# A change to a kernel

A Trainium2 kernel in raw Bass. Each change is traced through the code before it is run; then its result is given, and at the end why.

## The inputs

From the reference program:

~~~python
kernel_name = 'mk_hybrid_d1_jaxref_r4_8c7cec'
~~~

The reference program's inputs, by name, type and shape:

~~~text
L0_attn_a_x: float32 [4, 1024, 256]
L0_attn_a_Wd_q_w: float32 [256, 128]
L0_attn_a_Wd_q_b: float32 [128]
L0_attn_a_Wu_q_w: float32 [128, 256]
L0_attn_a_Wu_q_b: float32 [256]
L0_attn_a_Wq_r_w: float32 [128, 256]
L0_attn_a_Wq_r_b: float32 [256]
L0_attn_a_Wk_r_w: float32 [256, 256]
L0_attn_a_Wk_r_b: float32 [256]
L0_attn_a_Wd_kv_w: float32 [256, 128]
L0_attn_a_Wd_kv_b: float32 [128]
L0_attn_a_Wu_k_w: float32 [128, 256]
L0_attn_a_Wu_k_b: float32 [256]
L0_attn_a_Wu_v_w: float32 [128, 256]
L0_attn_a_Wu_v_b: float32 [256]
L0_attn_a_Wo_w: float32 [256, 256]
L0_attn_a_Wo_b: float32 [256]
L0_attn_b_W_x: float32 [256, 256]
L0_attn_b_W_z: float32 [256, 256]
L0_attn_b_W_params: float32 [96, 256]
L0_attn_b_conv_w: float32 [256, 1, 4]
L0_attn_b_W_dt: float32 [256, 64]
L0_attn_b_b_dt: float32 [256]
L0_attn_b_A_log: float32 [256, 16]
L0_attn_b_D_param: float32 [256]
L0_attn_b_W_out: float32 [256, 256]
L0_ffn_W_fc: float32 [1024, 256]
L0_ffn_W_proj: float32 [256, 1024]
~~~

## The kernel

This version passes the check below. Parts that the changes do not touch are left out, as marked.

~~~python
import numpy as np
from contextlib import ExitStack
import concourse.bass as bass
from concourse import mybir
F32 = mybir.dt.float32
BF16 = mybir.dt.bfloat16
I32 = mybir.dt.int32
ALU = mybir.AluOpType
ACT = mybir.ActivationFunctionType
AX_X = mybir.AxisListType.X
P = 128
B, S, D = 4, 1024, 256
# ... lines 13 to 15 left out
TPB = S // TW
# ... lines 17 to 20 left out
G = 4
NG = H // G
QT = S // P
# ... lines 24 to 27 left out
NS = 16
# ... lines 29 to 40 left out
            found[-1][2] += 1
        else:
            found.append([row, part, 1])
    return found
Q_RUNS, K_RUNS = runs_of(Q_PARTS), runs_of(K_PARTS)
STACK_LOAD = 16 * (len(K_RUNS) + 2 * len(Q_RUNS))
LIF_STEPS, BETA, THRESHOLD = 5, 0.9, 1.0
def spike_thresholds():
    f = np.float32
    def spikes(y):
        mem, count = f(0), 0
        for _ in range(LIF_STEPS):
            reset = f(mem - f(THRESHOLD) > 0)
            mem = f(f(f(f(BETA) * mem) + y) - f(reset * f(THRESHOLD)))
            count += int(mem - f(THRESHOLD) > 0)
        return count
    found = []
    for k in range(1, LIF_STEPS + 1):
        low, high = (int(np.array(v, f).view(np.int32)) for v in (0.0, 64.0))
        while high - low > 1:
            mid = (low + high) // 2
            if spikes(np.array(mid, np.int32).view(f)[()]) >= k:
                high = mid
            else:
                low = mid
        found.append(float(np.array(low, np.int32).view(f)))
    return found
THETA = spike_thresholds()
def by_itself(eng, waited):
    eng.sem_inc(waited, 1)
class Mem:
    def __init__(self, nc, ctx):
        self.nc, self.ctx = nc, ctx
        self.numbers = []
    def sb(self, name, shape, dt=F32, side=None):
        return self.ctx.enter_context(self.nc.sbuf_tensor(name, shape, dt, side=side))
    def bank(self, name):
        return self.ctx.enter_context(self.nc.psum_tensor(name, [P, TW], F32))
    def sem(self, name):
        sem = self.ctx.enter_context(self.nc.semaphore(name))
        self.numbers.append(sem.num)
        return sem
# ... lines 83 to 93 stand in the diff
    with ExitStack() as ctx:
        m = Mem(nc, ctx)
        ident, row_max, neg_max, neg_rest, neg_parts = (
            begun[n] for n in ("ident", "row_max", "neg_max", "neg_rest", "neg_parts"))
        norm = TokenNorm(m, x, ident, "_p")
        cosT = m.sb("cosT", [P, S])
        sinT = m.sb("sinT", [P, S])
        wdq = m.sb("wdq", [P, DC, LAT])
        wdkv = m.sb("wdkv", [P, DC, LAT])
        wq = m.sb("wq", [P, 2, D])
        wkc = m.sb("wkc", [P, D])
        wkr = m.sb("wkr", [P, DC, D])
        wv = m.sb("wv", [P, D])
        bv, bo, wo = m.sb("bv", [P, DC]), m.sb("bo", [P, D]), m.sb("wo_p", [P, DC, D])
        bv_wide = m.sb("bv_wide", [P, DC, P])
        bcol = m.sb("bcol", [P, 2 + 4 * SIDES])
        xn = m.sb("xn", [P, 2, DC, TW])
        ct = m.sb("ct", [P, 2, TW])
        rot = m.sb("rot", [P, SIDES, 4, TW])
        full = m.sb("full", [P, CHUNKS, TW])
        rest = m.sb("rest", [P, CHUNKS, TW])
        parts = m.sb("parts", [P, CHUNKS, 3, TW], BF16)
        tr_bank = [m.bank(f"tr_bank{c}") for c in range(DC)]
        bias_bank, lat_bank = m.bank("bias_bank"), m.bank("lat_bank")
        comp_banks, rot_banks = (ctx.enter_context(nc.psum_tensor(n, [P, DC, TW], F32)) for n in ("comp_banks", "rot_banks"))
        comp_bank, rot_bank = ([banks[:, c] for c in range(DC)] for banks in (comp_banks, rot_banks))
        ident_in, consts_in = m.sem("ident_in"), m.sem("consts_in")
        x_in = [m.sem("x_in0"), m.sem("x_in1")]
        bias_in, wide, bias_made, bias_kept = m.sem("bias_in"), m.sem("wide"), m.sem("bias_made"), m.sem("bias_kept")
        proj_ready, latent_kept, rotated = m.sem("proj_ready"), m.sem("latent_kept"), m.sem("rotated")
        summed, high_kept, mid_kept = m.sem("summed"), m.sem("high_kept"), m.sem("mid_kept")
        rest_ready, low_kept, v_kept = m.sem("rest_ready"), m.sem("low_kept"), m.sem("v_kept")
        stack_in, neg_in = m.sem("first_stack_in"), m.sem("first_neg_in")
        unit_ready, unit_max, top_ready, turned, neg_ready, neg_split, ones_set = (
            m.sem(n) for n in ("unit_ready", "unit_max", "top_ready", "first_turned", "first_neg", "first_split", "first_ones"))
        parts_out = [m.sem(f"parts_out{u}") for u in range(CHUNKS)]
        loads = [(wkr[:], io["Wk_r"].rearrange("(c p) n -> p c n", p=P)),
                 (wdkv[:], io["Wd_kv"].rearrange("(c p) n -> p c n", p=P)),
                 (wdq[:], io["Wd_q"].rearrange("(c p) n -> p c n", p=P)),
                 (bcol[:], io["bcol_attn"]), (cosT[:], io["cos"]), (sinT[:], io["sin"]),
                 (wq[:, 0, :], io["Wu_q"]), (wq[:, 1, :], io["Wq_r"]),
                 (wkc[:], io["Wu_k"]), (wv[:], io["Wu_v"])]
        bias_loads = [(bv[:], io["bv"]), (bo[:], io["bo"].partition_broadcast(P)),
                      (wo[:], io["Wo"].rearrange("(c p) n -> p c n", p=P))]
        CONSTS = 16 * len(loads)
        x_dram = io["x"].rearrange("b (i j p) d -> (b i) p j d", j=TW // P, p=P)
        KV, ROT_K, Q, V, COMP_K, ROT_Q, COMP_Q = 0, 1, 3, 4, 6, 8, 10
        UNITS = 12
# ... lines 142 to 147 stand in the diff
            return (1 - side) * DC
        @block.sync
        def _(sp):
            def load_x(t):
                if t >= 2:
                    sp.wait_ge(norm.scaled, BLOCKS * (t - 1))
                sp.dma_start(x[:, BLOCKS * t:BLOCKS * t + BLOCKS], x_dram[t]).then_inc(x_in[t % 2], 16)
            load_x(0)
            sp.dma_start(ident[:], io["ident"]).then_inc(ident_in, 16)
            for dst, src in loads[:4]:
                sp.dma_start(dst, src).then_inc(consts_in, 16)
            load_x(1)
            for dst, src in loads[4:]:
                sp.dma_start(dst, src).then_inc(consts_in, 16)
            load_x(2)
            for dst, src in bias_loads:
                sp.dma_start(dst, src).then_inc(bias_in, 16)
            for t in range(NT):
                b, half = t // TPB, t % TPB
                if t + 3 < NT:
                    load_x(t + 3)
                if t == TPB + 1:
                    for u in range(CHUNKS):
                        sp.wait_ge(parts_out[u], OUT * TPB)
                    for g in range(2):
                        load_stack(sp, split_scr, begun[f"qs{g}"], begun[f"ks{g}"], g, stack_in)
                for u in range(CHUNKS):
                    sp.wait_ge(low_kept, t * CHUNKS + u + 1)
                    side, c = 1 - u // DC, u % DC
                    for n in range(NG):
                        sp.dma_start(split_scr[(side * B + b) * NG + n, :, c * (HD // 2):(c + 1) * (HD // 2), :,
                                               half * TW:(half + 1) * TW].rearrange("s i j t -> (i j) s t"),
                                     parts[n * (P // NG):(n + 1) * (P // NG), u]).then_inc(parts_out[u], 16)
            sp.wait_ge(neg_split, 4)
            for part in range(3):
                sp.dma_start(begun["qs0"][SROWS + part:SROWS + part + 1, 0], neg_parts[:, 0, part, :]).then_inc(neg_in, 16)
            sp.wait_ge(stack_in, 2 * STACK_LOAD)
            sp.wait_ge(bias_in, 48)
            for u in range(CHUNKS):
                sp.wait_ge(parts_out[u], OUT * NT)
            sp.wait_ge(neg_in, 48)
        @block.gpsimd
        def _(pool):
            norm.start_pool(nc)
            pool.wait_ge(norm.set, 1)
            for g in range(2):
                nc.gpsimd.memset(begun[f"ks{g}"][SROWS:MROWS], 1.0).then_inc(ones_set, 1)
                pool.wait_ge(ones_set, g + 1)
# ... lines 196 to 211 left out
            nc.gpsimd.tensor_copy(neg_parts[:, 0, 0], neg_max[:, 0]).then_inc(neg_split, 1)
            pool.wait_ge(neg_split, 1)
            nc.gpsimd.tensor_tensor(neg_rest[:, 0], neg_max[:, 0], neg_parts[:, 0, 0], ALU.subtract).then_inc(neg_split, 1)
# ... lines 215 to 220 left out
        def _(pe):
# ... lines 222 to 226 left out
            def latent(t, u):
                if u == 0:
                    pe.wait_ge(latent_kept, t * 2 + 1)
                elif t:
# ... lines 231 to 236 left out
                    cols = slice(c * P, (c + 1) * P)
                    if side == 1:
                        if t:
                            pe.wait_ge(rotated, (t - 1) * SIDES * ROTS + ROTS + 2 * c + 2)
                        for k in range(DC):
                            mm = nc.tensor.matmul(rot_bank[c], wkr[:, k, cols], xn[:, t % 2, k],
                                                  start=(k == 0), stop=(k == DC - 1))
                    else:
                        pe.wait_ge(latent_kept, t * 2 + 2)
                        pe.wait_ge(rotated, t * SIDES * ROTS + 2 * c + 2)
                        mm = nc.tensor.matmul(rot_bank[c], wq[:, 1, cols], ct[:, 0], start=True, stop=True)
                    mm.then_inc(proj_ready, 1)
            def compact(t, side):
                for c in range(DC):
                    cols = slice(c * P, (c + 1) * P)
                    if side == 0 or t:
                        pe.wait_ge(summed, t * CHUNKS + (1 - side) * DC - DC + c + 1)
                    mm = nc.tensor.matmul(comp_bank[c], wkc[:, cols] if side == 1 else wq[:, 0, cols], ct[:, side],
                                          start=True, stop=True)
                    mm.then_inc(proj_ready, 1)
            def values(t):
                pe.wait_ge(latent_kept, t * 2 + 1)
                pe.wait_ge(norm.kept, t * DC + DC)
                for pair in range(2):
                    for j in range(2):
                        tok = slice((2 * pair + j) * P, (2 * pair + j + 1) * P)
                        mm = nc.tensor.matmul(tr_bank[pair][:, j * D:(j + 1) * D], ct[:, 1, tok], wv[:], start=True, stop=True)
                    mm.then_inc(proj_ready, 1)
            turn(0)
            pe.wait_ge(consts_in, CONSTS)
            for t in range(NT):
                pe.wait_ge(norm.kept, t * DC + DC)
                latent(t, 1)
                rotary(t, 1)
                latent(t, 0)
                values(t)
                compact(t, 1)
                if t + 1 < NT:
                    turn(t + 1)
                rotary(t, 0)
                compact(t, 0)
            pe.wait_ge(wide, 1)
            for c in range(DC):
# ... lines 280 to 286 stand in the diff
                elif n == 1:
                    pe.wait_ge(summed, NT * CHUNKS)
                else:
                    pe.wait_ge(unit_max, n - 1)
                for kh in range(2):
                    mm = nc.tensor.matmul(max_banks[n % 2][:, kh], begun["qs0"][0:SROWS, half, j, qt * P:(qt + 1) * P],
                                          begun["ks0"][0:SROWS, j, kh * TW:(kh + 1) * TW], start=True, stop=True)
                mm.then_inc(unit_ready, 1)
                if n == PAIRS // 2 + 2:
                    pe.wait_ge(v_kept, NT * 2)
                    pe.wait_ge(top_ready, 1)
                    nc.tensor.transpose(tr_bank[0][0:PAIRS // 2, 0:P], row_max[:, 0], ident[:]).then_inc(turned, 1)
        @block.scalar
        def _(act):
            nc.scalar.preload_act_table_set("natural_log_exp_and_others")
            def keep_xn(t):
                norm.keep(nc, act, t, tr_bank, lambda c: xn[:, t % 2, c])
            def keep_v(t):
                b, half = t // TPB, t % TPB
                for pair in range(2):
                    act.wait_ge(proj_ready, t * UNITS + V + pair + 1)
                    j = half * 4 + 2 * pair
                    nc.scalar.activation(vT[:, b * NG:(b + 1) * NG, j:j + 2, :].rearrange("p g j n -> p j g n"),
                                         tr_bank[pair][:].rearrange("p (j g n) -> p j g n", j=2, g=NG), ACT.Copy)\
                        .then_inc(v_kept, 1)
            def keep_latent(t, u):
                act.wait_ge(proj_ready, t * UNITS + (Q if u == 0 else KV) + 1)
                nc.scalar.activation(ct[:, u], lat_bank[:], ACT.Identity, bias=bcol[:, u:u + 1])\
                    .then_inc(latent_kept, 1)
            def high(t, side):
                for u in (parts_of(side), parts_of(side) + 1):
                    act.wait_ge(summed, t * CHUNKS + u + 1)
                    act.wait_ge(parts_out[u], OUT * t)
                    nc.scalar.activation(parts[:, u, 0], full[:, u], ACT.Copy).then_inc(high_kept, 1)
            def middle(t, side):
                for u in (parts_of(side), parts_of(side) + 1):
                    act.wait_ge(rest_ready, t * CHUNKS + u + 1)
                    nc.scalar.activation(parts[:, u, 1], rest[:, u], ACT.Copy).then_inc(mid_kept, 1)
            norm.guess(nc, act, 0)
            norm.scale(nc, act, 0, 0)
            norm.guess(nc, act, 1)
            keep_xn(0)
# ... lines 329 to 349 left out
        def _(dve):
# ... lines 351 to 353 left out
            def rotate(t, side):
                half = t % TPB
                bias = bcol[:, 2 + 4 * side:4 + 4 * side]
                cos, sin = (table[:, half * TW:(half + 1) * TW] for table in (cosT, sinT))
                r = rot[:, 1 - side]
                if t:
                    dve.wait_ge(summed, (t - 1) * CHUNKS + parts_of(side) + DC)
                for c, tables in enumerate(((cos, sin), (sin, cos))):
                    dve.wait_ge(proj_ready, t * UNITS + (ROT_K if side == 1 else ROT_Q) + c + 1)
                    for i, table in enumerate(tables):
                        nc.vector.scalar_tensor_tensor(r[:, 2 * c + i], rot_bank[c], bias[:, c:c + 1], table,
                                                       ALU.add, ALU.mult).then_inc(rotated, 1)
            def join(t, side):
                n = t * SIDES * ROTS + (1 - side) * ROTS
                bias = bcol[:, 4 + 4 * side:6 + 4 * side]
                r = rot[:, 1 - side]
                for c in range(DC):
                    dve.wait_ge(proj_ready, t * UNITS + (COMP_K if side == 1 else COMP_Q) + c + 1)
                    dve.wait_ge(rotated, n + (1 if c == 0 else 4))
                    nc.vector.scalar_tensor_tensor(comp_bank[c], comp_bank[c], bias[:, c:c + 1], r[:, 3 * c],
                                                   ALU.add, ALU.add).then_inc(rotated, 1)
                for c in range(DC):
                    u = parts_of(side) + c
                    dve.wait_ge(rotated, n + 5 + c)
                    if t:
                        dve.wait_ge(rest_ready, (t - 1) * CHUNKS + u + 1)
                        dve.wait_ge(high_kept, (t - 1) * CHUNKS + u + 1)
                    nc.vector.tensor_tensor(full[:, u], comp_bank[c], r[:, 2 - c], ALU.subtract if c == 0 else ALU.add)\
                        .then_inc(summed, 1)
            for t in range(2):
                statistics(t)
                norm.finish(nc, dve, t)
            dve.wait_ge(consts_in, CONSTS)
            for t in range(NT):
                rotate(t, 1)
                if t + 2 < NT:
                    statistics(t + 2)
                join(t, 1)
                if t + 2 < NT:
                    norm.finish(nc, dve, t + 2)
                rotate(t, 0)
                join(t, 0)
                if t == 0:
                    dve.wait_ge(bias_in, 48)
                    for c in range(DC):
                        ins = nc.vector.tensor_copy(bv_wide[:, c], bv[:, c:c + 1].to_broadcast([P, P]))
# ... lines 400 to 410 stand in the diff
                if n == PAIRS // 2 + 3:
# ... lines 412 to 418 stand in the diff
    for row, part, n in K_RUNS:
        eng.dma_start(k[row * HD:(row + n) * HD], k_in[part * HD:(part + n) * HD]).then_inc(done, 16)
    for row, part, n in Q_RUNS:
        for h in range(2):
            eng.dma_start(q[row * HD:(row + n) * HD, h], q_in[part * HD:(part + n) * HD, :, h * TW:(h + 1) * TW])\
                .then_inc(done, 16)
LOADED = 3
def early_heads(m):
    return {n: m.sb(n, shape, dt, side="right") for n, shape, dt in (
        ("recip_heads", [3 * H, B, S], BF16), ("o_in", [P, LOADED, DC, TW], F32), ("wo", [P, DC, D], F32),
        ("head_rows", [3 * H, D], F32), ("head_parts", [3 * H, D], BF16))}
def load_heads(sp, by_rows, o_in, t, done):
    b, half = t // TPB, t % TPB
    for c in range(DC):
        sp.dma_start(o_in[:, t % LOADED, c, :],
                     by_rows[b * H + c * (H // DC):b * H + (c + 1) * (H // DC), 0:HD, half * TW:(half + 1) * TW])\
            .then_inc(done, 16)
def split_recips(nc, dve, sums, parts, done):
    nc.vector.reciprocal(sums[:], sums[:]).then_inc(done, 1)
    dve.wait_ge(done, 1)
    nc.vector.tensor_copy(parts[:, 0], sums[:]).then_inc(done, 1)
    dve.wait_ge(done, 2)
    nc.vector.tensor_tensor(sums[:], sums[:], parts[:, 0], ALU.subtract).then_inc(done, 1)
    dve.wait_ge(done, 3)
    nc.vector.tensor_copy(parts[:, 1], sums[:]).then_inc(done, 1)
    dve.wait_ge(done, 4)
    nc.vector.tensor_tensor(parts[:, 2], sums[:], parts[:, 1], ALU.subtract).then_inc(done, 1)
def attend(nc, io, x, vT, split_scr, begun, o_scr, recip_scr, early, done_with):
    NGT = B * NG
    UNITS = G * QT * 2
# ... lines 449 to 462 stand in the diff
        EARLY = (B - 1) * H
        sums = m.sb("early_sums", [2 * EARLY, TW])
        recip_parts = m.sb("early_parts", [2 * EARLY, 3, TW], BF16)
        max_bank = [m.bank(f"max_bank{i}") for i in range(MB)]
        score_bank = [m.ctx.enter_context(nc.psum_tensor(f"score_bank{i}", [P, 2, TW], F32)) for i in range(2)]
        o_bank = m.bank("o_bank")
        ones_set, v_set = m.sem("ones_set"), m.sem("v_set")
        stack_in = [m.sem(f"stack_in{i}") for i in range(3)]
        max_ready, reduced, row_max_ready = m.sem("max_ready"), m.sem("reduced"), m.sem("row_max_ready")
        turned, neg_ready, neg_split = m.sem("turned"), m.sem("neg_ready"), m.sem("neg_split")
        max_rows_in = [m.sem(f"max_rows_in{i}") for i in range(2)]
        scores_ready, probs_ready, pv_done = m.sem("scores_ready"), m.sem("probs_ready"), m.sem("pv_done")
        o_kept = m.sem("o_kept")
        o_out = [m.sem(f"o_out{i}") for i in range(2)]
        sums_in, recip_split, recips_out, recips_in, early_in = (
            m.sem(n) for n in ("early_sums_in", "early_split", "early_out", "early_back", "early_heads"))
        by_rows = o_scr.rearrange("g (j r) t -> (g j) r t", r=2 * HD)
        pool_waited = m.sem("pool_waited_attend")
        recip_heads, o_in, head_rows, head_parts = (early[n] for n in ("recip_heads", "o_in", "head_rows", "head_parts"))
# ... lines 482 to 488 stand in the diff
                    body(it * 3 + r, r, it, True)
            body(NGT - 1, (NGT - 1) % 3, (NGT - 1) // 3, False)
        @block.sync
        def _(sp):
            sp.sem_clear(done_with)
            for h in range(2):
                sp.sem_inc(max_rows_in[h], 64 if h == 0 else 16)
                sp.sem_inc(o_out[h], 16)
            def load(g, r):
                load_stack(sp, split_scr, qs[r], ks[r], g, stack_in[r])
            def max_rows(g, r, h):
                sp.wait_ge(neg_split, g * 8 + 4 * h + 12)
                for part in range(3):
                    sp.dma_start(qs[r][SROWS + part:SROWS + part + 1, h], neg_parts[:, h, part, :]).then_inc(max_rows_in[h], 16)
            def o_to_dram(g, h):
                sp.wait_ge(o_kept, g * 2 + h + 3)
                sp.dma_start(o_scr[bass.ds(g, 1), :, h * TW:(h + 1) * TW].rearrange("a p t -> (a p) t"), o_sb[:, h])\
                    .then_inc(o_out[h], 16)
            def early_batches():
                for h in range(2):
                    sp.wait_ge(o_out[h], 16 * (NGT - 1) + 16)
                sp.dma_start(sums[:], by_rows[0:EARLY, HD, :].rearrange("g (h t) -> g h t", t=TW)).then_inc(sums_in, 16)
                for t in range(LOADED):
                    load_heads(sp, by_rows, o_in, t, early_in)
                for part in range(3):
                    sp.dma_start(head_rows[part * H:(part + 1) * H], io["head_of"]).then_inc(head_in, 16)
                sp.dma_start(early["wo"][:], io["Wo"].rearrange("(c p) n -> p c n", p=P)).then_inc(head_in, 16)
                sp.wait_ge(recip_split, 5)
                sp.dma_start(recip_scr[:, 0:EARLY].rearrange("s g (h t) -> (g h) s t", t=TW), recip_parts[:])\
                    .then_inc(recips_out, 16)
                sp.wait_ge(recips_out, 16)
                for part in range(3):
                    sp.dma_start(recip_heads[part * H:(part + 1) * H, 0:B - 1],
                                 recip_scr[part, 0:EARLY].rearrange("(b h) t -> h b t", h=H)).then_inc(recips_in, 16)
            def body(g, r, with_next=True, with_load=True):
                max_rows(g, r, 1)
                if with_load:
                    sp.wait_ge(scores_ready, g * 2 * STEPS + 1)
                    load(g + 2, (r + 2) % 3)
                if with_next:
                    max_rows(g + 1, (r + 1) % 3, 0)
                else:
# ... lines 531 to 533 left out
            for g in range(2):
                sp.sem_inc(stack_in[g], STACK_LOAD)
# ... lines 536 to 546 left out
        def _(pool):
            pool.sem_inc(neg_split, 12)
            nc.gpsimd.memset(vg[0][:, :, :, HD:], 1.0).then_inc(ones_set, 1)
            pool.wait_ge(ones_set, 1)
            def v_of(g, r):
                pool.wait_ge(pv_done, g * STEPS + STEPS)
                by_itself(pool, pool_waited)
                nc.gpsimd.tensor_copy(vg[r][:, :, :, 0:HD], vT[:, bass.ds(g, 1), :, :]
                                      .rearrange("p a k (j i) -> p (a k) j i", i=HD)).then_inc(v_set, 1)
            def split(g, h):
                n = g * 8 + 4 * h + 8
                pool.wait_ge(neg_ready, g * 2 + h + 1)
                pool.wait_ge(max_rows_in[h], g * 48 + 16)
                by_itself(pool, pool_waited)
                nc.gpsimd.tensor_copy(neg_parts[:, h, 0], neg_max[:, h]).then_inc(neg_split, 1)
                pool.wait_ge(neg_split, n + 1)
                nc.gpsimd.tensor_tensor(neg_rest[:, h], neg_max[:, h], neg_parts[:, h, 0], ALU.subtract)\
                    .then_inc(neg_split, 1)
                pool.wait_ge(neg_split, n + 2)
                by_itself(pool, pool_waited)
                nc.gpsimd.tensor_copy(neg_parts[:, h, 1], neg_rest[:, h]).then_inc(neg_split, 1)
                pool.wait_ge(neg_split, n + 3)
                nc.gpsimd.tensor_tensor(neg_parts[:, h, 2], neg_rest[:, h], neg_parts[:, h, 1], ALU.subtract)\
                    .then_inc(neg_split, 1)
            def add_biases(g):
                part = x[:, bass.ds(g * (T // P // NGT), T // P // NGT)]
                nc.gpsimd.tensor_tensor(part, part, begun["b_row"][:].unsqueeze(1).to_broadcast([P, T // P // NGT, D]), ALU.add)\
                    .then_inc(biased, 1)
            def body(g, r, it, with_next):
                split(g, 1)
                if with_next:
                    v_of(g + 1, (r + 1) % 3)
                    split(g + 1, 0)
                add_biases(g)
            v_of(0, 0)
            pool.wait_ge(v_set, 1)
            for i in (1, 2):
                nc.gpsimd.memset(vg[i][:, :, :, HD:], 1.0).then_inc(ones_set, 1)
                pool.wait_ge(ones_set, i + 1)
            nc.gpsimd.memset(ks[2][SROWS:MROWS], 1.0).then_inc(ones_set, 1)
            pool.wait_ge(ones_set, 4)
            groups(pool, body)
            pool.wait_ge(head_in, 16 * 4)
            nc.gpsimd.tensor_copy(head_parts[:], head_rows[:]).then_inc(head_set, 1)
        @block.tensor
# ... lines 592 to 598 stand in the diff
                pe.wait_ge(reduced, g * UNITS + a + 1)
                nc.tensor.matmul(max_bank[(r + a) % MB][:], qs[r][0:SROWS, half, j, qt * P:(qt + 1) * P],
                                 ks[r][0:SROWS, j, kh * TW:(kh + 1) * TW], start=True, stop=True)\
                    .then_inc(max_ready, 1)
            def turn(g, h, bank):
                pe.wait_ge(row_max_ready, g * 2 + h + 1)
                nc.tensor.transpose(bank[0:HU // 2, 0:P], row_max[:, h], ident[:]).then_inc(turned, 1)
            def scores(g, r, s, pair):
                pe.wait_ge(probs_ready, g * 2 * STEPS + 2 * s + pair + 1)
                qh, kt = s // QT, s % QT
                for j in (2 * pair, 2 * pair + 1):
                    mm = nc.tensor.matmul(score_bank[pair][:, j % 2], ks[r][0:MROWS, j, kt * P:(kt + 1) * P],
                                          qs[r][0:MROWS, qh, j, :], start=True, stop=True)
                mm.then_inc(scores_ready, 1)
            def body(g, r, it, with_next):
                for s in range(STEPS):
                    if s % QT == 0:
# ... lines 616 to 641 stand in the diff
                qh, kt = s // QT, s % QT
                if s == 0:
                    pe.wait_ge(v_set, g + 1)
                    pe.wait_ge(ones_set, 3)
                if kt == 0:
                    pe.wait_ge(o_kept, g * 2 + qh + 2)
                pe.wait_ge(probs_ready, g * 2 * STEPS + 2 * s + 4)
                for j in range(G):
# ... lines 650 to 656 stand in the diff
            act.sem_inc(probs_ready, 2)
            def body(g, r, it, with_next):
                for s in range(STEPS):
                    act.wait_ge(pv_done, g * STEPS + (3 * STEPS + s - 1))
                    for pair in range(2):
                        act.wait_ge(scores_ready, g * 2 * STEPS + 2 * s + pair + 2)
                        nc.scalar.activation(probs[:, s % 2, 2 * pair:2 * pair + 2], score_bank[pair][:], ACT.Exp,
                                             scale=SOFTMAX_SCALE).then_inc(probs_ready, 1)
# ... lines 665 to 672 stand in the diff
                dve.wait_ge(max_ready, g * UNITS + a + 1)
                nc.vector.tensor_reduce(mx[:, a // HU, a % HU:a % HU + 1], max_bank[(r + a) % MB][:], AX_X, ALU.max)\
                    .then_inc(reduced, 1)
            def both_halves(g, h):
                dve.wait_ge(reduced, g * UNITS + (h + 1) * HU + MB)
                nc.vector.tensor_reduce(row_max[:, h], mx[:, h].rearrange("p (u k) -> p u k", k=2), AX_X, ALU.max)\
                    .then_inc(row_max_ready, 1)
            def negate(g, h, bank):
                dve.wait_ge(turned, g * 2 + h + 1)
                dve.wait_ge(neg_split, g * 8 + 4 * h + 4)
                nc.vector.tensor_scalar(neg_max[:, h], bank[0:HU // 2, 0:P], -1.0, None, ALU.mult)\
                    .then_inc(neg_ready, 1)
            def keep_o(g, qh):
                dve.wait_ge(pv_done, g * STEPS + (3 * STEPS + (qh + 1) * QT))
                dve.wait_ge(o_out[qh], g * 16 + 16)
                nc.vector.tensor_copy(o_sb[:, qh], o_bank[:]).then_inc(o_kept, 1)
            def body(g, r, it, with_next):
                for s in range(STEPS):
                    for i in range(4):
                        if i == 3 and s == TURN_NOW:
                            negate(g, 1, turn_bank(r, s))
                        if i == 3 and s == TURN_NEXT and with_next:
                            negate(g + 1, 0, turn_bank(r, s))
                        if i == 3 and s == 0 and r > 0:
# ... lines 697 to 711 stand in the diff
class TokenNorm:
    def __init__(self, m, x, ident, tag, scaled_x=None):
        self.x, self.ident = x, ident
        self.stats, self.moments = m.sb("stats" + tag, [P, BLOCKS, 6]), m.sb("moments" + tag, [P, BLOCKS, 2])
        self.log_var, self.guess_rs, self.step, self.rs, self.neg_mean = (
            m.sb(n + tag, [P, BLOCKS]) for n in ("log_var", "guess_rs", "step", "rs", "neg_mean"))
        self.eps_col = m.sb("eps_col" + tag, [P, 1])
        self.scaled_x = m.sb("scaled_x" + tag, [P, BLOCKS, D]) if scaled_x is None else scaled_x
        self.set, self.counted, self.moments_made, self.guessed, self.stepped, self.factors, self.scaled, self.turned, self.kept = (
            m.sem(n + tag) for n in ("norm_set", "counted", "moments_made", "guessed", "stepped", "factors", "scaled",
                                     "turned", "kept"))
    def start_pool(self, nc):
        nc.gpsimd.memset(self.eps_col[:], EPS).then_inc(self.set, 1)
    def statistics(self, nc, dve, k, t):
        if k:
            dve.wait_ge(self.guessed, 2 * k)
        for b in range(BLOCKS):
            nc.vector.bn_stats(self.stats[:, b], self.x[:, BLOCKS * t + b]).then_inc(self.counted, 1)
        for b in range(BLOCKS):
            dve.wait_ge(self.counted, BLOCKS * k + b + 1)
            nc.vector.bn_aggr(self.moments[:, b], self.stats[:, b]).then_inc(self.moments_made, 1)
    def guess(self, nc, act, k):
        if k:
            act.wait_ge(self.factors, k)
        else:
            act.wait_ge(self.set, 1)
        act.wait_ge(self.moments_made, BLOCKS * k + BLOCKS)
        nc.scalar.activation(self.log_var[:], self.moments[:, :, 1], ACT.Ln, bias=self.eps_col[:]).then_inc(self.guessed, 1)
        act.wait_ge(self.guessed, 2 * k + 1)
        nc.scalar.activation(self.guess_rs[:], self.log_var[:], ACT.Exp, scale=-0.5).then_inc(self.guessed, 1)
    def finish(self, nc, dve, k):
        dve.wait_ge(self.guessed, 2 * k + 2)
        nc.vector.scalar_tensor_tensor(self.step[:], self.moments[:, :, 1], EPS, self.guess_rs[:], ALU.add, ALU.mult)\
            .then_inc(self.stepped, 1)
        dve.wait_ge(self.stepped, 3 * k + 1)
        nc.vector.scalar_tensor_tensor(self.step[:], self.step[:], -0.5, self.guess_rs[:], ALU.mult, ALU.mult)\
            .then_inc(self.stepped, 1)
        dve.wait_ge(self.stepped, 3 * k + 2)
        if k:
            dve.wait_ge(self.scaled, BLOCKS * k)
        nc.vector.scalar_tensor_tensor(self.rs[:], self.step[:], 1.5, self.guess_rs[:], ALU.add, ALU.mult)\
            .then_inc(self.stepped, 1)
# ... lines 754 to 763 left out
    def turn(self, nc, pe, k, banks):
        for b in range(BLOCKS):
            pe.wait_ge(self.scaled, BLOCKS * k + b + 1)
            for c in range(DC):
                mm = nc.tensor.transpose(banks[c][:, b * P:(b + 1) * P], self.scaled_x[:, b, c * P:(c + 1) * P], self.ident[:])
# ... lines 769 to 774 left out
def merge_heads(nc, io, x, o_scr, recip_scr, early, xn, ident, more_loads):
    with ExitStack() as ctx:
# ... lines 777 to 784 left out
        norm = TokenNorm(m, x, ident, "_mh")
# ... lines 786 to 795 left out
        def _(sp):
            sp.dma_start(sums[:], by_rows[HEADS0:, HD, :].rearrange("g (h t) -> g h t", h=PT)).then_inc(sums_in, 16)
            sp.dma_start(ident[:], io["ident"]).then_inc(ident_in, 16)
# ... lines 799 to 811 left out
        def _(pe):
            def spread_tile(t):
                b, half = t // TPB, t % TPB
# ... lines 815 to 818 left out
                for c in range(DC):
                    nc.tensor.matmul(spread_bank[c][:], head_parts[:, c * P:(c + 1) * P],
                                     recip_heads[:, b, half * TW:(half + 1) * TW], start=True, stop=True).then_inc(spread, 1)
# ... lines 822 to 885 left out
    begun = {n: m.sb(n, shape, dt, side="right") for n, shape, dt in (
        ("d_diag", [P, DC, P], F32), ("rec_diag", [P, DC * NS, P], F32), ("ones", [P, 1], F32),
        ("small_any", [P, 1], F32), ("small_int", [1, 1], I32), ("par", [R + 2 * NS, TW], F32),
        ("dt", [P, 2, DC, TW], F32), ("u0", [P, DC, TW], F32), ("bc", [P, BC, 2, TW], F32))}
# ... lines 890 to 905 left out
def feed_forward(nc, x, tag, given, ident, out=None, xn_first=None, io=None, xn_scan=None, xn_scr=None, more_loads=(), w=None,
# ... lines 907 to 909 left out
    with ExitStack() as ctx:
# ... lines 911 to 915 left out
        own = TokenNorm(m, x, ident, tag + "o")
# ... lines 917 to 925 left out
        if begun is not None:
# ... lines 927 to 936 left out
            forth = TokenNorm(m, x, ident, tag + "s")
# ... lines 938 to 979 left out
        def _(pool):
            own.start_pool(nc)
            if begun is not None:
# ... lines 983 to 987 left out
                nc.gpsimd.tensor_tensor(begun["rec_diag"][:], ident[:].unsqueeze(1).to_broadcast([P, DC * NS, P]),
# ... lines 989 to 991 left out
        def _(pe):
# ... lines 993 to 1006 left out
            for t in range(NT):
# ... lines 1008 to 1020 left out
                if t + 1 < NT:
                    if t and begun is not None:
                        pe.wait_ge(forth.kept, DC * t)
                    elif t:
# ... lines 1025 to 1109 left out
        def _(dve):
# ... lines 1111 to 1127 left out
            def make_weights():
                for c in range(DC):
                    nc.vector.tensor_scalar(begun["d_diag"][:, c], ident[:], w["d_par"][:, c:c + 1], None, ALU.mult)\
# ... lines 1131 to 1145 left out
                nc.vector.tensor_reduce(begun["small_any"][:], neg_a.rearrange("p c n -> p (c n)"), AX_X, ALU.add)\
# ... lines 1147 to 1185 left out
def scan_weights(m, io):
    w = {n: m.sb(n + "_s", shape) for n, shape in (
        ("wx", [P, DC, D]), ("wz", [P, DC, D]), ("wout", [P, DC, D]), ("wpar", [P, DC, R + 2 * NS]), ("wdt", [R, D]),
        ("wtap", [P, TAPS, DC, D]), ("b_dt", [P, DC]), ("d_par", [P, DC]), ("ident", [P, P]), ("decay", [P, 6, DC, NS]))}
# ... lines 1190 to 1195 left out
def scan(nc, io, x, xn, xn_scr, w, begun, bc_scr, next_loads, xn_next):
# ... lines 1197 to 1202 left out
    with ExitStack() as ctx:
# ... lines 1204 to 1216 left out
        norm = TokenNorm(m, x, w["ident"], "_nx", e_part[:].rearrange("p c (j d) -> p (c j) d", d=D))
# ... lines 1218 to 1231 left out
        UNITS = NT * NS
# ... lines 1233 to 1268 left out
        def _(pool):
# ... lines 1270 to 1289 left out
            for g in range(UNITS):
                if g + AHEAD < UNITS:
# ... lines 1292 to 1295 left out
        def _(pe):
# ... lines 1297 to 1300 left out
            def parameters(t):
# ... lines 1302 to 1304 left out
                elif t == TPB:
# ... lines 1306 to 1389 left out
            for g in range(UNITS - LAG, UNITS):
# ... lines 1391 to 1395 left out
        def _(act):
# ... lines 1397 to 1503 left out
            keep_state(UNITS - 2)
            keep_state(UNITS - 1)
        @block.vector
        def _(dve):
# ... lines 1508 to 1562 left out
            def tiles(with_small):
                scale(0, 0, with_small)
                for t in range(NT):
                    more = t + 1 < NT
                    for n in range(NS):
# ... lines 1568 to 1572 left out
                        if g + 1 < UNITS:
# ... lines 1574 to 1597 left out
            if on_dve(UNITS - 1):
                weigh(UNITS - 1)
# ... lines 1600 to 1602 left out
def lay_out(v):
# ... lines 1604 to 1614 left out
    out = {
        "x": at("x"), "ident": np.eye(P, dtype=np.float32),
# ... lines 1617 to 1628 left out
def program(nc, io, out):
# ... lines 1630 to 1634 left out
    with ExitStack() as ctx:
        x = ctx.enter_context(nc.sbuf_tensor("x", [P, T // P, D], F32))
        merging = ExitStack()
        with ExitStack() as first:
            vT = first.enter_context(nc.sbuf_tensor("vT", [P, B * NG, QT, G * HD], F32))
# ... lines 1640 to 1643 left out
        with ExitStack() as second:
# ... lines 1645 to 1648 left out
            ident = w["ident"]
            with ExitStack() as feed:
                given = feed_weights(Mem(nc, feed), io, "_f1")
                merge_heads(nc, io, x, o_scr, recip_scr, early, given[2], ident, given[3])
                merging.close()
                begun = first_scan_tile(m)
                feed_forward(nc, x, "_f1", given[:3], ident, io=io, xn_scan=xn_scan, xn_scr=xn_scr, more_loads=loads, w=w,
# ... lines 1656 to 1663 left out
            feed_forward(nc, x, "_f2", (wfc_last, wpr_last, xn_last), ident, out=out, xn_first=xn_next)
# ... lines 1665 to 1674 left out
~~~

## The check

Each version is built for the chip and then run in the instruction-level simulator with its race detector on. The run must end, and the outputs must be finite and agree with the reference within bounds. A version can fail by a data race, a semaphore race, a deadlock, NaN or inf, wrong values, a read of memory that it has not written, or a refusal by the build. The simulator fills memory that was never written with NaN and refuses most reads of bytes that still belong to an earlier tile. The race detector takes semaphore waits and drains, with what follows from them, as order. Queue order serves between TensorE's matmuls and transposes, except in the row-tile case below; on another engine it does not order a compute instruction's write after an earlier compute instruction's read, whatever the distance. It also counts as data races, when nothing orders them, two engines on one PSUM bank and 32-partition quadrant, reads included; two matmuls from different row tiles of one tiling mode into one bank and quadrant; and two Pool instructions in which different Q7 cores both read or both write the same 16 partitions, the cores being counted from each operand's start partition. A wait on an engine's compute instruction covers its earlier compute instructions. Most reads of SBUF or PSUM bytes last written under another tensor's name are refused, padding included.

## Change 1, to the kernel above

~~~diff
--- before.py
+++ after.py
@@ -83,11 +83,12 @@
     def semaphores(self):
         assert self.numbers == list(range(self.numbers[0], self.numbers[-1] + 1))
         return range(self.numbers[0], self.numbers[-1] + 1)
+AHEAD_STEPS = 12
 def first_groups(m):
     units = G * QT
     return {n: m.sb(n, shape, dt) for n, shape, dt in (
         ("qs0", [P, 2, G, TW], BF16), ("qs1", [P, 2, G, TW], BF16), ("ks0", [P, G, S], BF16), ("ks1", [P, G, S], BF16),
-        ("ident", [P, P], F32), ("row_max", [P, 2, units // 2], F32), ("neg_max", [units // 2, 2, P], F32),
+        ("ident", [P, P], F32), ("mx", [P, 2, units], F32), ("row_max", [P, 2, units // 2], F32), ("neg_max", [units // 2, 2, P], F32),
         ("neg_rest", [units // 2, 2, P], F32), ("neg_parts", [units // 2, 2, 3, P], BF16), ("b_row", [P, D], F32))}
 def project(nc, io, x, vT, split_scr, begun):
     SIDES = 2
@@ -142,6 +143,7 @@
         ROTS = 6
         OUT = 16 * NG
         PAIRS = G * QT
+        FIRST_PAIRS = 2 * AHEAD_STEPS
         max_banks = (rot_banks, comp_banks)
         block = ctx.enter_context(nc.Block())
         def parts_of(side):
@@ -280,7 +282,7 @@
                 mm = nc.tensor.matmul(bias_bank[:, 0:D], bv_wide[:, c], wo[:, c], start=(c == 0), stop=(c == DC - 1))
             mm.then_inc(bias_made, 1)
             pe.wait_ge(stack_in, 2 * STACK_LOAD)
-            for n in range(PAIRS):
+            for n in range(FIRST_PAIRS):
                 half, j, qt = n // (PAIRS // 2), n % (PAIRS // 2) // 4, n % 4
                 if n == 0:
                     pe.wait_ge(rotated, (NT - 1) * SIDES * ROTS + ROTS + 4)
@@ -400,11 +402,15 @@
                     ins.then_inc(wide, 1)
             dve.wait_ge(bias_made, 1)
             nc.vector.tensor_tensor(begun["b_row"][:], bias_bank[:, 0:D], bo[:], ALU.add).then_inc(bias_kept, 1)
-            for n in range(PAIRS):
+            for n in range(FIRST_PAIRS):
                 half, i = n // (PAIRS // 2), n % (PAIRS // 2)
                 dve.wait_ge(unit_ready, n + 1)
-                nc.vector.tensor_reduce(row_max[:, half, i:i + 1], max_banks[n % 2][:].rearrange("p a t -> p (a t)"),
-                                        AX_X, ALU.max).then_inc(unit_max, 1)
+                if half == 0:
+                    nc.vector.tensor_reduce(row_max[:, 0, i:i + 1], max_banks[n % 2][:].rearrange("p a t -> p (a t)"),
+                                            AX_X, ALU.max).then_inc(unit_max, 1)
+                else:
+                    nc.vector.tensor_reduce(begun["mx"][:, 1, 2 * i:2 * i + 2], max_banks[n % 2][:], AX_X, ALU.max)\
+                        .then_inc(unit_max, 1)
                 if n == PAIRS // 2 - 1:
                     dve.wait_ge(unit_max, n + 1)
                     nc.vector.sem_inc(top_ready, 1)
@@ -412,7 +418,7 @@
                     dve.wait_ge(turned, 1)
                     nc.vector.tensor_scalar(neg_max[:, 0], tr_bank[0][0:PAIRS // 2, 0:P], -1.0, None, ALU.mult)\
                         .then_inc(neg_ready, 1)
-            dve.wait_ge(unit_max, PAIRS)
+            dve.wait_ge(unit_max, FIRST_PAIRS)
         return m.semaphores()
 def load_stack(eng, split_scr, q, k, g, done):
     q_in, k_in = (split_scr[bass.ds(g + side * B * NG, 1)].rearrange("a s r j t -> (a s r) j t") for side in range(2))
@@ -449,14 +455,15 @@
     HU = UNITS // 2
     STEPS = 2 * QT
     MB = 3
-    TURN_NOW, TURN_NEXT = 2, 10
+    STILL = STEPS - AHEAD_STEPS
+    TURN_NOW, TURN_NEXT = STILL, STILL + QT
     with ExitStack() as ctx:
         m = Mem(nc, ctx)
         qs = [begun["qs0"], begun["qs1"], m.sb("qs2", [P, 2, G, TW], BF16)]
         ks = [begun["ks0"], begun["ks1"], m.sb("ks2", [P, G, S], BF16)]
         vg = [m.sb(f"vg{i}", [P, QT, G, 2 * HD]) for i in range(3)]
         probs = m.sb("probs", [P, 2, G, TW])
-        mx = m.sb("mx", [P, 2, HU])
+        mx = begun["mx"]
         ident, row_max, neg_max, neg_rest, neg_parts = (
             begun[n] for n in ("ident", "row_max", "neg_max", "neg_rest", "neg_parts"))
         o_sb = m.sb("o_sb", [P, 2, TW])
@@ -482,7 +489,11 @@
         head_in, head_set, biased = m.sem("head_in"), m.sem("head_set"), m.sem("biased")
         block = ctx.enter_context(nc.Block())
         def turn_bank(r, s):
-            return max_bank[(r + 1 + 4 * (s + 1)) % MB]
+            return max_bank[(r + 4 * (s + 1 + AHEAD_STEPS)) % MB]
+        def maxima_of(g, r, s, i):
+            if s < STILL:
+                return g, r, 4 * (s + AHEAD_STEPS) + i
+            return g + 1, (r + 1) % 3, 4 * (s - STILL) + i
         def groups(eng, body):
             with eng.Fori(0, (NGT - 1) // 3) as it:
                 for r in range(3):
@@ -592,7 +603,7 @@
         def _(pe):
             pe.sem_inc(scores_ready, 1)
             pe.sem_inc(pv_done, 3 * STEPS)
-            pe.sem_inc(max_ready, UNITS)
+            pe.sem_inc(max_ready, 4 * AHEAD_STEPS)
             pe.sem_inc(turned, 1)
             def for_max(g, r, a):
                 half, j, qt, kh = a // HU, a % HU // 8, a % 8 // 2, a % 2
@@ -616,26 +627,26 @@
                         pe.wait_ge(max_rows_in[s // QT], g * 48 + 64)
                     if s == QT:
                         pe.wait_ge(ones_set, 4)
-                    if s == 0 and with_next:
+                    if s == STILL and with_next:
                         pe.wait_ge(stack_in[(r + 1) % 3], it * STACK_LOAD + STACK_LOAD * (1 + (r + 1) // 3))
                     for pair in range(2):
                         scores(g, r, s, pair)
-                        if with_next:
+                        if with_next or s < STILL:
                             if s in (TURN_NOW + 1, TURN_NEXT + 1) and pair == 0:
                                 pe.wait_ge(neg_ready, g * 2 + (2 if s == TURN_NOW + 1 else 3))
-                            for_max(g + 1, (r + 1) % 3, 4 * s + pair)
-                    if with_next:
-                        for_max(g + 1, (r + 1) % 3, 4 * s + 2)
+                            for_max(*maxima_of(g, r, s, pair))
+                    if with_next or s < STILL:
+                        for_max(*maxima_of(g, r, s, 2))
                     if s > 0:
                         pv(g, r, s - 1)
                     elif r > 0:
                         pv(g - 1, r - 1, STEPS - 1)
                     if s == TURN_NOW or s == TURN_NEXT and with_next:
                         if with_next:
-                            pe.wait_ge(reduced, g * UNITS + UNITS + 4 * s + 2 + MB)
+                            pe.wait_ge(reduced, g * UNITS + 4 * (s + AHEAD_STEPS) + 2 + MB)
                         turn(g if s == TURN_NOW else g + 1, 1 if s == TURN_NOW else 0, turn_bank(r, s))
-                    if with_next:
-                        for_max(g + 1, (r + 1) % 3, 4 * s + 3)
+                    if with_next or s < STILL:
+                        for_max(*maxima_of(g, r, s, 3))
                 if r == 2 or not with_next:
                     pv(g, r, STEPS - 1)
             def pv(g, r, s):
@@ -650,7 +661,6 @@
                     mm = nc.tensor.matmul(o_bank[32 * j:32 * j + 32, :], vg[r][:, kt, j], probs[:, s % 2, j],
                                           start=(kt == 0), stop=(kt == QT - 1))
                 mm.then_inc(pv_done, 1)
-            pe.wait_ge(ones_set, 1)
             groups(pe, body)
         @block.scalar
         def _(act):
@@ -665,8 +675,8 @@
             groups(act, body)
         @block.vector
         def _(dve):
-            dve.sem_inc(reduced, MB + UNITS)
-            dve.sem_inc(row_max_ready, 2)
+            dve.sem_inc(reduced, MB + 4 * AHEAD_STEPS)
+            dve.sem_inc(row_max_ready, 1)
             dve.sem_inc(neg_ready, 1)
             dve.sem_inc(o_kept, 2)
             def maximum(g, r, a):
@@ -697,15 +707,15 @@
                             keep_o(g - 1, 1)
                         if i == 3 and s == QT:
                             keep_o(g, 0)
-                        if with_next:
-                            maximum(g + 1, (r + 1) % 3, 4 * s + i)
-                        elif s == 4 and i == 0:
+                        if with_next or s < STILL:
+                            maximum(*maxima_of(g, r, s, i))
+                        elif s == STILL and i == 0:
                             dve.wait_ge(sums_in, 16)
                             split_recips(nc, dve, sums, recip_parts, recip_split)
-                    if s == QT - 1 and with_next:
+                    if s == STILL - 1:
+                        both_halves(g, 1)
+                    if s == STILL + QT - 1 and with_next:
                         both_halves(g + 1, 0)
-                if with_next:
-                    both_halves(g + 1, 1)
                 if r == 2 or not with_next:
                     keep_o(g, 1)
             groups(dve, body)
~~~

### Trace

1. Hunks in order.
 (a) `AHEAD_STEPS = 12`; `mx` [P, 2, 64] moves into `first_groups`.
 (b) `FIRST_PAIRS = 24`.
 (c) The PE pair loop in `project` shrinks to 24 pairs.
 (d) The DVE loop there shrinks too: half 0 still writes `row_max`, half 1 writes `begun["mx"][:, 1, ...]`.
 (e) The closing `unit_max` wait becomes 24.
 (f) `STILL = 4`, `TURN_NOW, TURN_NEXT = 4, 12`; `mx = begun["mx"]`.
 (g) New `turn_bank`, and `maxima_of`.
 (h) `max_ready` starts at 48; PE's `stack_in` wait moves to s = 4; `for_max` takes shifted units; the `reduced` wait before a turn changes; `pe.wait_ge(ones_set, 1)` goes.
 (i) `reduced` starts at 51, `row_max_ready` at 1.
 (j) DVE maxima shift; `split_recips` sits at s = STILL; `both_halves` moves to the ends of s = 3 and s = 11.

2. Constants. `o_bank[32 * j:32 * j + 32, :]` receives `vg[r][:, kt, j]`, which is 2·HD wide, so HD = 16, H = 16 and NG = 4. QT = 8, UNITS = 64, HU = 32, STEPS = 16, PAIRS = 32, NGT = 16. `groups` runs five trips of three (g = 0..14), then `body(15, 0, 5, False)`.

3. Project's half 1: does the pair numbering match the unit numbering? Pair n = 16 gives i = 0 and writes mx columns 0 and 1; n = 23 gives i = 7 and columns 14 and 15. In attend, unit a = 2n + kh has half a // 32 and column a % 32, so units 32..47 are covered. The first step of attend takes a = 4·12 = 48, and s = 3 ends at 63. All 32 columns of half 1 are written before `both_halves(0, 1)`. The reduction of [P, 2, TW] along X yields [P, 2], which fits the slice. The special pairs n = 18 (PE) and n = 19 (DVE) remain below 24, so the turn of half 0 still happens.

4. Counters on the first trip. PE at a = 48 waits `reduced` ≥ 49 and finds 51; a = 51 waits 52, which is the first reduction. DVE waits `max_ready` ≥ 49, met by the first matmul from 48. Banks are (r + a) % 3; the step from a = 63 under r to a = 0 under r + 1 goes to (r + 64) % 3 = (r + 1) % 3, continuous. `both_halves(0, 1)` waits 64 + 3 = 67 = 51 + 16, correct. It raises `row_max_ready` to 2, and `turn(0, 1)` waits 2.

5. Turn bank on a middle trip: can the transpose meet a live maximum? At s = 4 the bank is (r + 68) % 3 = (r + 2) % 3. The units of that step, a = 0..3 of g + 1, use banks r+1, r+2, r, r+1. PE waits `reduced` ≥ 64g + 69, meaning 64g + 66 units done, so a = 1 has left bank r+2. Unit a = 3 takes r+1. Unit a = 4 takes r+2 at s = 5, behind `neg_ready` ≥ 2g + 2, which `negate(g, 1)` supplies. At s = 12 the same arithmetic applies with 2g + 3. These close on the semaphores.

6. Rewrites on DVE, where queue order does not order a write after a read. `mx[:, 1]` is read by `both_halves(g, 1)` at s = 3 and rewritten from s = 12. Between them stands `dve.wait_ge(turned, g * 2 + h + 1)` in `negate(g, 1)`; that turn waited for `row_max_ready`, raised by the reduction's completion. `mx[:, 0]` is read at s = 11 and rewritten at s = 4 of the next group, behind `negate(g + 1, 0)`. `row_max` is rewritten only after the matching `turned` was awaited. No race here.

7. The removed `pe.wait_ge(ones_set, 1)`. The maxima read rows 0:SROWS, which `stack_in` covered in `project`. `pv` keeps `pe.wait_ge(ones_set, 3)`, and s = 8 keeps the wait for 4. Nothing depended on the removed line alone.

8. Stack loads. `load(g + 2, (r + 2) % 3)` overwrites the slot of g − 1 after `scores_ready` ≥ 32g + 1, that is, after all scores of g − 1. The still-running maxima of body g read slot r (g itself) and slot r + 1, never g − 1. PE reads slot r + 1 only after its `stack_in` wait at s = 4. This holds.

9. Last trip, g = 15, r = 0, with_next False. For s = 0..3 both engines do units 48..63, and `both_halves(15, 1)` runs at the end of s = 3. At s = 4 PE calls `turn(15, 1, ...)`; it lacks the `reduced` wait, but `row_max_ready` ≥ 32 follows all reductions, so the bank is free. PE can complete this turn.

10. DVE at s = 4 of the same trip: in which order do its two tasks stand? The loop over i runs 0..3. At i = 0, `with_next or s < STILL` is false, so `elif s == STILL and i == 0:` executes `dve.wait_ge(sums_in, 16)` and `split_recips`. Only at i = 3 does `if i == 3 and s == TURN_NOW: negate(g, 1, ...)` run. Before the change `TURN_NOW` was 2, so the negate preceded the s = 4 block; now it follows it.

11. Who raises `sums_in`? Only the load in `early_batches`, on the sync queue, after `sp.wait_ge(o_out[h], 16 * (NGT - 1) + 16)`, i.e. 256. `o_out` starts at 16 and gains 16 per group, so all of groups 0..14 must have been stored. The call site lies in left-out lines, yet its place is bounded: `body` is shared by every trip of the loop, and `groups` runs straight from the loop into `body(15, ...)`. A call before `groups` or inside a looped body would block on stores that come later. Hence it stands after the start of `body(15, ...)`, whose first line is `max_rows(g, r, 1)`.

12. `max_rows(15, 0, 1)` waits `neg_split` ≥ 15·8 + 4 + 12 = 136. `neg_split` starts at 12 and gains 4 per split; 136 arrives with the fourth increment of `split(15, 1)`. That split waits `neg_ready` ≥ 32. `neg_ready` starts at 1; negates up to (15, 0) bring it to 31, so the 32nd is `negate(15, 1)`.

13. The ring is closed: DVE stands at `sums_in` ahead of `negate(15, 1)`; Pool waits for that negate in `split(15, 1)`; sync waits for the split in `max_rows(15, 0, 1)`; and the `sums_in` load is behind that wait. No other engine increments any of these counts. PE goes on to s = 8 and stops at `max_rows_in[1]` ≥ 15·48 + 64.

14. Weighing. Bank rotation, counters, rewrites of `mx` and slot reuse hold for groups 0..14. The fault in steps 10 to 13 holds on every schedule, since each leg is program order within a queue plus a wait that nothing else can satisfy. Space grows by about 256 bytes per partition during `project`, with no total to form. The forecast is that the run stops in the last group of the attention with DVE, Pool, sync and PE waiting on each other.

Verdict before the run: it deadlocks (chance of passing: 4 in 100).

### Result

The version deadlocked.

~~~text
DeadlockException: Deadlock detected!
simulate(): machine quiescent with 12 timeline(s) still parked — deadlock:
  Core 0: SP waits for PL, PL waits for DVE, DVE waits for SP.
  The program has branches, so an instruction said to be still to come may never run.
  Core 0: SP is stuck at I-2164 (DMACopy, kernel.py:513): neg_split (Sem149) is 132 and must be >= 136. PL I-2434 (TensorCopy, kernel.py:572) would add 1, but comes 1 instruction after I-2433, where PL is stuck; 3 more instructions would add to it.
  Core 0: PL is stuck at I-2433 (EventSemaphore, just before kernel.py:572): neg_ready (Sem148) is 31 and must be >= 32. DVE I-5898 (TensorScalarPtr, kernel.py:693) would add 1, but comes 6 instructions after I-5887, where DVE is stuck.
  Core 0: DVE is stuck at I-5887 (Reciprocal, kernel.py:443): early_sums_in (Sem158) is 0 and must be >= 16. SP I-2
~~~

## Trying a fix

Steps 10 to 13 found it. SP holds `neg_split` at 132 of 136, PL holds `neg_ready` at 31 of 32, and DVE holds `early_sums_in` at 0 of 16 before its negate. The message is cut after DVE's line. The recip split must follow `negate(15, 1)`, so it moves one step later.

~~~diff
--- before.py
+++ after.py
@@ -710,5 +710,5 @@
                         if with_next or s < STILL:
                             maximum(*maxima_of(g, r, s, i))
-                        elif s == STILL and i == 0:
+                        elif s == STILL + 1 and i == 0:
                             dve.wait_ge(sums_in, 16)
                             split_recips(nc, dve, sums, recip_parts, recip_split)
~~~

At s = 4, i = 3 DVE now negates (15, 1), bringing `neg_ready` to 32; the split reaches 136, sync passes `max_rows(15, 0, 1)` and can load the sums. The wait at s = 5 still precedes `keep_o(15, 0)` at s = 8, as it did in the passing kernel. No count or space total changes. The remaining risk is a fault in the last group or later that the deadlock hid; bank and counter checks show none. Chance of passing: 91 in 100.

The patched version passed the check.

The pass confirms that nothing behind the deadlock fails the check; the patched version was not run on a chip. The patch cures the fault: at s = 5 the `sums_in` wait stands behind the negate of s = 4, and no wait is added. It keeps the whole change and gives up only the place of `split_recips`, one step later in the last body. That sync can then load the sums rests partly on left-out lines 531 to 533.

## Why change 1 failed

The rule comes from the code: an engine's queue runs in order, so a wait blocks everything behind it, including work that the awaited producer needs. In the kernel before the change the `split_recips` block already stood at s = 4, and `TURN_NOW` = 2 placed the negate two steps earlier. A chip would hang too (not run): the Trainium skill's hang page lists an unsatisfiable set of semaphore waits as a cause.

The trace in hindsight. Steps 10 to 13 decided the case. One statement in step 1 is false: it gives "`mx` [P, 2, 64]", but `units = G * QT` makes it [P, 2, 32], the width that step 3 uses.

Step 11 takes sync's loop to be `groups`, but sync's `def body(g, r, with_next=True, with_load=True)` does not fit the call `body(NGT - 1, (NGT - 1) % 3, (NGT - 1) // 3, False)`, which would pass 5 as `with_next`; sync's own loop is likely in left-out lines. The conclusion that the load comes after `max_rows(15, 0, 1)` holds all the same: SP stood at that wait while `early_sums_in` was still 0.

Step 7 rests on left-out row definitions. Step 13's stop of PE is likely, since the printed part of the message does not show it. Step 14 wrongly counts PE among the engines that wait on each other: the ring in the message is SP, PL and DVE, and by step 13 PE only waits on it. The patched version changes only the block's place, so its pass agrees, within the check, with what steps 5 to 7 say of the bank, of `mx` and of the removed `ones_set` wait.

To carry over. When a change moves a step constant in a software pipeline, check in every form of the body, the last, shortened one included, the order of any blocking wait tied to a step against the work on that queue that must release the awaited producer.
